# A change to a kernel

A Trainium2 kernel in raw Bass. Each change is traced through the code before it is run; then its result is given, and at the end why.

## The inputs

From the reference program:

~~~python
kernel_name = 'mk_macaron_d1_jaxref_r8_4b6b0a'
~~~

The reference program's inputs, by name, type and shape:

~~~text
L0_attn_x: float32 [1, 2048, 256]
L0_attn_w_project: float32 [768, 256]
L0_attn_w_out: float32 [256, 256]
L0_ffn_gate_W_packed: int32 [2048, 128]
L0_ffn_gate_scales: float32 [2048, 8]
L0_ffn_up_W_packed: int32 [2048, 128]
L0_ffn_up_scales: float32 [2048, 8]
L0_ffn_down_W_packed: int32 [256, 1024]
L0_ffn_down_scales: float32 [256, 64]
~~~

## The kernel

This version passes the check below. Parts that the changes do not touch are left out, as marked.

~~~python
import concourse.bass as bass
from concourse import mybir
from contextlib import ExitStack
def macaron_block(nc, x, w_project, w_out, gate_packed, gate_scales, up_packed, up_scales,
                  down_packed, down_scales, out):
    f32, f16, i32 = mybir.dt.float32, mybir.dt.float16, mybir.dt.int32
    ALU, ACT, AX = mybir.AluOpType, mybir.ActivationFunctionType, mybir.AxisListType
    P = 128
    T, D = x.shape[1], x.shape[2]
    F = gate_packed.shape[0]
    BLK = D // gate_scales.shape[1]
    HEADS, HD = 16, D // 16
    TT = T // P
    CT = 512
    NCH = T // CT
    TPC = CT // P
    NT = F // P
    KT = D // P
    NJ = NT // 2
    EPS = 1e-5
    GH = 4
    NG = HEADS // GH
    NPAIR = HEADS // 2
    BIG = 30000.0
    MSCALE = 256.0
    MSCALE_PAIR = 0x5C005C00
    EXP_SCALE = float(HD) ** -0.5
    X_POW, W_POW, P_POW, V_POW = 11, 12, 14, 6
    I_POW = -8
    FP4_POW = 14
    ctx = ExitStack()
    with ctx:
        def sb(name, shape, dt):
            return ctx.enter_context(nc.sbuf_tensor(name, shape, dt))
        def sem(name):
            return ctx.enter_context(nc.semaphore(name))
        xres = sb("xres", [P, TT * D], f32)
        yn = sb("yn", [P, TPC, D], f32)
        xT = sb("xT", [P, 2, 2, KT, CT], f16)
        wg = sb("wg", [P, 2, KT, F], f16)
        wu = sb("wu", [P, 2, KT, F], f16)
        wd = sb("wd", [P, NT, 2 * D], f16)
        wp = sb("wp", [P, 2, KT, 3 * D], f16)
        wo = sb("wo", [P, KT, 2 * D], f16)
        v1 = sb("v1", [P, TT, HEADS, HD + 1], f32)
        ident = sb("ident", [P, P], f32)
        big_id = sb("big_id", [P, P], f16)
        tri_a = sb("tri_a", [P, P], f16)
        tri_b = sb("tri_b", [P, P], f16)
        zero_rows = sb("zero_rows", [2, P], f16)
        sg = sb("sg", [P, NT, D // BLK], f32)
        su = sb("su", [P, NT, D // BLK], f32)
        sd = sb("sd", [P, KT, F // BLK], f32)
        amax = sb("amax", [P, 5], f32)
        amax_all = sb("amax_all", [P, 5], f32)
        pow_r = sb("pow_r", [P, 5], f32)
        pow_i = sb("pow_i", [P, 5], f32)
        mul_w = sb("mul_w", [P, 5], f32)
        gelu_in = sb("gelu_in", [P, 1], f32)
        kappa = sb("kappa", [P, 1], f32)
        s_down = sb("s_down", [P, 1], f32)
        s_qk = sb("s_qk", [P, 1], f32)
        s_out = sb("s_out", [P, 1], f32)
        tmp1 = sb("tmp1", [P, 1], f32)
        stats = sb("stats", [P, TPC, 6], f32)
        mv = sb("mv", [P, TPC, 2], f32)
        neg_mean = sb("neg_mean", [P, TPC], f32)
        rstd = sb("rstd", [P, TPC], f32)
        minus_half = sb("minus_half", [P, TPC], f32)
        half_sum = sb("half_sum", [P, 2, D], f32)
        m_part = sb("m_part", [P, 2, 2, 16], f32)
        m_split = sb("m_split", [P, 2, 2, 2, 8], f16)
        m_rows = sb("m_rows", [32, 2, P], f16)
        ident16 = sb("ident16", [P, P], f16)
        att = sb("att", [P, 2, D], f32)
        attT = sb("attT", [P, 2, 2, KT, P], f16)
        recip = sb("recip", [P, 2, HEADS], f32)
        oT = sb("oT", [P, NG, CT], f32)
        qreg = sb("qreg", [P, 2, 2, NPAIR, CT], f16)
        kreg = sb("kreg", [P, NPAIR, T], f16)
        wreg = sb("wreg", [P, 8, CT], f32)
        qflat = qreg[:, :, :, :, :].rearrange("p c h a t -> p (c h a t)")
        inter = qflat.rearrange("p (s n t) -> p s n t", s=2, n=NT)
        kflat = kreg[:, :, :].rearrange("p a t -> p (a t)").bitcast(i32)
        gate_nat, up_nat, down_nat = (kflat[:, k * 2048:(k + 1) * 2048] for k in range(3))
        proj_nat = kflat[:, 6144:6144 + 1536].bitcast(f32)
        out_nat = kflat[:, 7680:8192].bitcast(f32)
        code_pair = [[oT[:, 2 * k + m, :].bitcast(i32) for m in range(2)] for k in range(2)]
        v_flat = v1[:, :, :, :].rearrange("p a h e -> p (a h e)")
        vals = [v_flat[:, 1024 * k:1024 * (k + 1)] for k in range(4)]
        gelu_ring = wreg[:, 0:3, :]
        prod_ring = wreg[:, 3:6, :]
        qk_flat = wreg[:, :, :].bitcast(f16).rearrange("p a b -> p (a b)")\
            .rearrange("p (r s m t) -> p r s m t", r=2, s=2, m=4)
        qk_dram = nc.dram_tensor("qk_split", [2, 4, P, T], f16, kind="Internal").ap()
        ps = ctx.enter_context(nc.psum_tensor("ps", [P, 8 * 512], f32))
        def bank(b, n=512, at=0):
            return ps[:, 512 * b + at:512 * b + at + n]
        s_scales, s_packed = sem("scales_in"), [sem(f"packed_in{k}") for k in range(3)]
        s_proj_in, s_out_in = sem("proj_in"), sem("w_out_in")
        s_x = [sem(f"x_in{k}") for k in range(NCH)]
        s_const = sem("constants")
        s_pool = sem("pool_step")
        s_dve = sem("dve_step")
        s_amax, s_amax_all = sem("amax"), sem("amax_all")
        s_scaled = sem("scales_scaled")
        s_code = sem("codes_decoded")
        s_vals = sem("weights_decoded")
        s_wt = sem("weights_transposed")
        s_wh, s_wl = sem("weights_high"), sem("weights_low")
        s_stats, s_yn = sem("stats_ready"), sem("normalised")
        s_xt, s_xh, s_xl = sem("x_transposed"), sem("xT_high"), sem("xT_low")
        s_gate, s_up = sem("gate_products"), sem("up_products")
        s_gelu, s_prod = sem("gelu_done"), sem("product_done")
        s_ihigh, s_inter = sem("inter_high"), sem("inter_ready")
        s_down_done, s_half, s_resid = sem("down_products"), sem("residual_half"), sem("residual_done")
        s_qk_ps, s_v_ps = sem("qk_products"), sem("v_products")
        s_qkh, s_qkl, s_v = sem("qk_high"), sem("qk_low"), sem("v_ready")
        s_qk_out, s_ones = sem("qk_in_dram"), sem("key_ones")
        s_kstack = [sem(f"key_stacks_in{k}") for k in range(NCH)]
        s_qstack = [sem(f"query_stacks_in{k}") for k in range(NCH)]
        s_qzero = sem("query_stacks_zeroed")
        s_slot, s_slot_read = sem("slot_written"), sem("slot_read")
        s_mneg = sem("maxima_ready")
        s_mdma = [sem("max_rows_in0"), sem("max_rows_in1")]
        s_score, s_p, s_pv, s_o = sem("scores"), sem("probs"), sem("pv_done"), sem("o_read")
        s_store = sem("stored")
        block = ctx.enter_context(nc.Block())
        NPIECE = 4
        pieces = [(m, q) for q in range(NPIECE) for m in range(2)] + [(2, q) for q in range(NPIECE)]
        groups = [(("gate", "up", "down")[m], 2 * q + a) for m, q in pieces for a in range(2)] + \
                 [("proj", j) for j in range(3)] + [("out", 0)]
        W_BANKS = 2
        FIRST_PIECES = 2
        behind = [[] for _ in range(NT)]
        for p, n in zip(range(FIRST_PIECES, 3 * NPIECE), (0, 1, 3, 4, 6, 8, 9, 10, 11, 12)):
            behind[n] += [2 * p, 2 * p + 1]
        behind[13] += [6 * NPIECE, 6 * NPIECE + 1]
        behind[14] += [6 * NPIECE + 2, 6 * NPIECE + 3]
        POWER_TILE, PROJ_TILE = 3, 6
        DECODE_AHEAD = 4
        LEAD = 1700
        steps = [(NG * c + g, c, g, j) for c in range(NCH) for g in range(NG) for j in range(TPC * (c + 1))]
        first_step = {}
        for t, (n, _, _, _) in enumerate(steps):
            first_step.setdefault(n, t)
        NGRP = NG * NCH
        def max_units(c, g):
            units = []
            for q in range(TPC):
                i = TPC * c + q
                n = P * (i + 1)
                if n <= 512:
                    for h in (0, 2):
                        units.append(([(h, i, 0, n), (h + 1, i, 0, n)], n, (0, q, h, 2)))
                else:
                    for h in range(GH):
                        units.append(([(h, i, 0, min(n, 1024))], min(n, 1024), (0, q, h, 1)))
                    if n > 1536:
                        for h in range(GH):
                            units.append(([(h, i, 1024, n)], n - 1024, (1, q, h, 1)))
                    elif n > 1024:
                        for h in (0, 2):
                            units.append(([(h, i, 1024, n), (h + 1, i, 1024, n)], n - 1024, (1, q, h, 2)))
            return units
        def columns(unit):
            return sum(k1 - k0 for _, _, k0, k1 in unit[2][0]) + 128
        def step_columns(t):
            _, c, _, j = steps[max(t, 0)]
            return min(CT, P * (TPC * (c + 1) - j)) + 128
        plan = {t: [] for t in range(-1, len(steps) + 1)}
        for n in range(NGRP):
            c, g = n // NG, n % NG
            units = [("unit", n, u) for u in max_units(c, g)]
            start, end = (end if n else 0), first_step[n]
            while sum(step_columns(k) for k in range(end, first_step[n])) < LEAD:
                end -= 1
            todo, done, t = sum(columns(u) for u in units), 0, start
            room = [step_columns(k) for k in range(start, end)]
            for u in units:
                while n and t < end - 1 and sum(room[:t + 1 - start]) * todo <= done * sum(room):
                    t += 1
                plan[max(t, -1) if n else -1].append(u)
                done += columns(u)
            plan[max(end - 1, -1)].append(("negate", n, None))
            plan[max(end, 0) if n else -1].append(("rows", n, None))
        first = plan[-1].index(("negate", 0, None))
        own_units, later = plan[-1][:first], [u for u in plan[-1][first + 1:] if u != ("rows", 0, None)]
        early = [own_units[2 * m:2 * m + 2] for m in range(4)]
        early[3].append(("negate", 0, None))
        early += [[("rows", 0, None)]] + [[] for _ in range(TPC - 1)]
        for k, u in enumerate(later):
            early[4 + TPC * k // len(later)].append(u)
        plan[-1] = [u for stage in early for u in stage]
        for c in range(NCH):
            for q in range(TPC):
                i = TPC * c + q
                for stage, kind in enumerate(("o", "split", "project")):
                    if c < NCH - 1:
                        plan[first_step[NG * (c + 1)] + 2 + q + stage].append((kind, i, None))
        for k in range(TPC + 2):
            for stage, kind in ((2, "project"), (1, "split"), (0, "o")):
                if 0 <= k - stage < TPC:
                    plan[len(steps)].append((kind, TPC * (NCH - 1) + k - stage, None))
        LN_STEP = first_step[NG + 1] + 1
        plan[LN_STEP].append(("statistics", 2 * NCH, None))
        plan[LN_STEP + 3].append(("transpose", 2 * NCH, None))
        in_slots = [(kind, n) for t in sorted(plan) for kind, n, _ in plan[t] if kind not in ("negate", "statistics")]
        place = {item: k + 1 for k, item in enumerate(in_slots) if item[0] != "unit"}
        score_bank, last_in_bank, user = [], [], {}
        for b in range(GH * len(steps)):
            k = b - GH * first_step[NGRP - 1]
            score_bank.append(b % 3 if k < 0 else (0, 1, 2, 4, 5, 6, 7)[k % 7])
            last_in_bank.append(user.get(score_bank[b]))
            user[score_bank[b]] = b
        @block.sync
        def _(sp):
# ... lines 218 to 221 left out
            sp.dma_start(sd[:, :, :], down_scales.rearrange("(k p) b -> p k b", p=P)).then_inc(s_scales, 16)
            for k, (dst, src) in enumerate(((gate_nat, gate_packed), (up_nat, up_packed))):
                sp.dma_start(dst.rearrange("p (j r) -> p j r", j=NJ),
                             src.rearrange("(j p two) c -> p j (two c)", p=P, two=2)).then_inc(s_packed[k], 16)
# ... lines 226 to 231 left out
            def stack_source(c, m0, half, part):
                return qk_dram[part, m0:m0 + 2, :, CT * c:CT * (c + 1)]\
                    .rearrange("m (p a d) t -> a d (m p) t", a=2, d=HD)[half]
            def load_keys(c, which):
                for k in which:
                    half, row = k // 3, k % 3
                    r = 64 * half + HD * row
                    sp.dma_start(kreg[r:r + HD, :, CT * c:CT * (c + 1)],
                                 stack_source(c, 2, half, (0, 0, 1)[row])).then_inc(s_kstack[c], 16)
            def load_queries(c):
                if c >= 2:
                    sp.wait_ge(s_score, GH * first_step[NG * (c - 1)])
                for half in range(2):
                    for row in range(3):
                        r = 64 * half + HD * row
                        sp.dma_start(qreg[r:r + HD, c % 2, half, :, :],
                                     stack_source(c, 0, half, (0, 1, 0)[row])).then_inc(s_qstack[c], 16)
                    if c >= 2:
                        r = 64 * half + 3 * HD
                        sp.dma_start(qreg[r:r + 2, c % 2, half, :, :].rearrange("r a (q t) -> r (a q) t", t=P),
                                     zero_rows[:, :].unsqueeze(1).to_broadcast([2, NPAIR * TPC, P]))\
                          .then_inc(s_qstack[c], 16)
            sp.wait_ge(s_ones, 1)
            for c in range(NCH):
                cols = slice(CT * c, CT * (c + 1))
                sp.wait_ge(s_qkl, 4 * c + 4)
                sp.dma_start(qk_dram[:, :, :, cols].rearrange("s m p t -> p s m t"),
# ... lines 259 to 266 left out
            for n in range(NGRP):
                c, g = n // NG, n % NG
                sp.wait_ge(s_slot_read, place['rows', n])
                for a in range(2):
                    r = 64 * a + 3 * HD
                    dst = qreg[r:r + 2, c % 2, a, 2 * g:2 * g + 2, :].rearrange("r a t -> r (a t)")
                    sp.dma_start(dst.rearrange("r (k q) -> r k q", q=P),
                                 m_rows[16 * a:16 * a + 16, n % 2, :]).then_inc(s_mdma[n % 2], 16)
# ... lines 275 to 278 left out
            for c in range(NCH):
                sp.wait_ge(s_resid, 1 + TPC * (NCH + c + 1))
                sp.dma_start(out[0, CT * c:CT * (c + 1), :].rearrange("(n p) d -> p n d", p=P),
                             xres[:, TPC * D * c:TPC * D * (c + 1)].rearrange("p (n d) -> p n d", d=D))\
                  .then_inc(s_store, 16)
            sp.wait_ge(s_store, 16 * NCH)
        def normalise(pool, own, job, chunk):
            pool.wait_ge(s_stats, job + 1)
            own(pool.tensor_scalar(neg_mean[:, :], mv[:, :, 0], -1.0, None, ALU.mult))
            own(pool.tensor_scalar(rstd[:, :], mv[:, :, 1], EPS, 2.0 ** (-2 * X_POW), ALU.add, ALU.mult))
            own(pool.tensor_tensor(rstd[:, :], rstd[:, :], minus_half[:, :], ALU.pow))
            if job:
                pool.wait_ge(s_xt, job)
            for n in range(TPC):
                last = pool.tensor_scalar(yn[:, n, :], xres[:, D * (TPC * chunk + n):D * (TPC * chunk + n + 1)],
                                          neg_mean[:, n:n + 1], rstd[:, n:n + 1], ALU.add, ALU.mult)
            last.then_inc(s_yn, 1)
        @block.gpsimd
        def _(pool):
            step = [0]
            def own(ins):
                ins.then_inc(s_pool, 1)
                step[0] += 1
                pool.wait_ge(s_pool, step[0])
            own(pool.memset(ident[:, :], 0.0))
            pool.affine_select(out=ident[:, :], in_=ident[:, :], compare_op=ALU.not_equal, fill=1.0,
                               base=0, pattern=[[-1, P]], channel_multiplier=1).then_inc(s_const, 1)
            own(pool.memset(minus_half[:, :], -0.5))
            own(pool.memset(ident16[:, :], 0.0))
            own(pool.affine_select(out=ident16[:, :], in_=ident16[:, :], compare_op=ALU.not_equal, fill=1.0,
                                   base=0, pattern=[[-1, P]], channel_multiplier=1))
            def all_reduce(k, cols):
                pool.wait_ge(s_amax, k)
                pool.partition_all_reduce(amax_all[:, cols], amax[:, cols], P, bass.bass_isa.ReduceOp.max)\
                    .then_inc(s_amax_all, 1)
            all_reduce(1, slice(0, 3))
            pool.wait_ge(s_scaled, 1)
            def decoded(n):
                m, q = pieces[n]
                pool.wait_ge(s_code, n + 1)
                if n >= 4:
                    pool.wait_ge(s_wt, 2 * (n - 4) + 2)
                rows = 4 if m < 2 else KT
                codes = [c.bitcast(f16).rearrange("p (r j two) -> p r j two", r=rows, two=2)[:, :, :, 1]
                         for c in code_pair[n % 2]]
                scales = (sg[:, 4 * q:4 * q + 4, :], su[:, 4 * q:4 * q + 4, :], sd[:, :, 16 * q:16 * q + 16])[m]
                for k in range(2):
                    dst = vals[n % 4].rearrange("p (r k j) -> p r k j", r=rows, k=2)[:, :, k, :]\
                        .rearrange("p r (b e) -> p r b e", e=BLK // 2)
                    last = pool.tensor_tensor(
                        dst, codes[k].rearrange("p r (b e) -> p r b e", e=BLK // 2),
                        scales.unsqueeze(3).to_broadcast(list(dst.shape)), ALU.mult)
                last.then_inc(s_vals, 1)
            for n in range(6):
                decoded(n)
                if n == 1:
                    normalise(pool, own, 0, 0)
            for n in range(NT):
                pool.wait_ge(s_ihigh, n + 1)
                pool.tensor_tensor(inter[:, 1, n, :], prod_ring[:, n % 3, :], inter[:, 0, n, :],
                                   ALU.subtract).then_inc(s_inter, 1)
                if behind[n] and behind[n][0] // 2 + DECODE_AHEAD < 3 * NPIECE:
                    decoded(behind[n][0] // 2 + DECODE_AHEAD)
                if n == POWER_TILE - 1:
                    all_reduce(2, slice(3, 5))
                if n == PROJ_TILE:
                    pool.wait_ge(s_scaled, 2)
                    pool.tensor_scalar(proj_nat, proj_nat, mul_w[:, 3:4], None, ALU.mult)
                    pool.tensor_scalar(out_nat, out_nat, mul_w[:, 4:5], None, ALU.mult).then_inc(s_scaled, 1)
                if n == 12:
                    normalise(pool, own, 1, 1)
            pool.memset(tri_a[:, :], -BIG)
            pool.memset(tri_b[:, :], -BIG)
            pool.memset(zero_rows[:, :], 0.0)
            own(pool.memset(big_id[:, :], 0.0))
            pool.affine_select(out=big_id[:, :], in_=big_id[:, :], compare_op=ALU.not_equal, fill=BIG,
                               base=0, pattern=[[-1, P]], channel_multiplier=1)
            pool.affine_select(out=tri_a[:, :], in_=tri_a[:, :], compare_op=ALU.is_gt, fill=0.0,
                               base=0, pattern=[[-1, P]], channel_multiplier=1)
            last = pool.affine_select(out=tri_b[:, :], in_=tri_b[:, :], compare_op=ALU.is_gt, fill=0.0,
                                      base=0, pattern=[[1, P]], channel_multiplier=-1)
            last.then_inc(s_const, 1)
            pool.wait_ge(s_const, 2)
            pool.wait_ge(s_wt, len(groups))
            pool.memset(v1[:, :, :, :], 1.0)
            pool.memset(kflat, MSCALE_PAIR).then_inc(s_ones, 1)
            pool.wait_ge(s_ones, 1)
            for job in range(2, 3 * NCH):
                normalise(pool, own, job, job % NCH)
                if job == NCH + 1:
                    pool.wait_ge(s_down_done, 1 + TPC * NCH)
                    pool.memset(qflat.bitcast(i32), 0).then_inc(s_qzero, 1)
                    pool.wait_ge(s_qzero, 1)
        def w_bank(k):
            return bank(4 + k % W_BANKS)
        def group_banks(k):
            kind, j = groups[k]
            src = w_bank(k).rearrange("p (k n) -> p k n", k=KT)
            if kind in ("gate", "up", "proj"):
                w = {"gate": wg, "up": wu, "proj": wp}[kind]
                return src, [w[:, s, :, 256 * j:256 * j + 256] for s in range(2)]
            w, a = (wd, 2 * j) if kind == "down" else (wo, 0)
            return src, [w[:, a:a + 2, D * s:D * s + D] for s in range(2)]
        def down_bank(n):
            return bank(4 + n % 2)
        XT_BANKS = ps[:, 6 * 512:8 * 512].rearrange("p (k t) -> p k t", k=KT)
        def copy_o(act, n, t):
            c, g = n // NG, n % NG
            if c and g == 0:
                act.wait_ge(s_slot, place["o", TPC * c - 1])
            act.wait_ge(s_pv, t)
            act.activation(oT[:, g, :], bank(3), ACT.Copy).then_inc(s_o, 1)
        @block.scalar
        def _(act):
            for k in range(NCH):
                if k == 1:
                    act.wait_ge(s_packed[1], 16)
                act.dma_start(xres[:, TPC * D * k:TPC * D * (k + 1)].rearrange("p (n d) -> p n d", d=D),
                              x[0, CT * k:CT * (k + 1), :].rearrange("(n p) d -> p n d", p=P)).then_inc(s_x[k], 16)
            act.sem_inc(s_gelu, 1)
            def weights_high(k):
                src, (high, _) = group_banks(k)
                act.wait_ge(s_wt, k + 1)
                act.activation(high, src, ACT.Copy).then_inc(s_wh, 1)
            def x_high(job, buf=0):
                act.wait_ge(s_xt, job + 1)
                act.activation(xT[:, buf, 0, :, :], XT_BANKS, ACT.Copy).then_inc(s_xh, 1)
            def ffn_chunk(cc, job, first=False):
                for n in range(NT):
                    act.wait_ge(s_gate, cc * NT + (n + 1))
                    act.wait_ge(s_prod, cc * NT + (1 if n < 3 else n - 1))
                    act.activation(gelu_ring[:, n % 3, :], bank(n % 2), ACT.Gelu_apprx_tanh,
                                   scale=gelu_in[:, 0:1]).then_inc(s_gelu, 1)
                    for k in behind[n] if first else ():
                        weights_high(k)
                if job is not None:
                    x_high(job)
            for k in range(2 * FIRST_PIECES):
                weights_high(k)
                if k == 3:
                    x_high(0)
            ffn_chunk(0, 1, first=True)
            with act.Fori(1, NCH - 1) as c:
                ffn_chunk(c, c + 1)
# ... lines 423 to 437 left out
            act.wait_ge(s_qk_out, 16 * NCH)
            for t, (n, c, g, j) in enumerate(steps):
                if n and t == first_step[n]:
                    read_o = (n - 1, t)
                else:
                    read_o = None
                q0 = max(0, P * (j - TPC * c))
                for h in range(GH):
                    b = GH * t + h
                    act.wait_ge(s_score, b + 1)
                    if b >= 8:
                        act.wait_ge(s_pv, (b - 8) // GH + 1)
                    act.activation(wreg[:, b % 8, 0:CT - q0], bank(score_bank[b], CT - q0), ACT.Exp,
                                   scale=EXP_SCALE).then_inc(s_p, 1)
                if read_o is not None:
                    copy_o(act, *read_o)
            copy_o(act, NGRP - 1, len(steps))
            ffn_chunk(NCH, 2 * NCH + 1)
            with act.Fori(1, NCH - 1) as c:
# ... lines 457 to 459 left out
        def _(dve):
            step = [0]
            def own(ins):
                ins.then_inc(s_dve, 1)
                step[0] += 1
                dve.wait_ge(s_dve, step[0])
            dve.sem_inc(s_prod, 1)
            dve.sem_inc(s_resid, 1)
            dve.wait_ge(s_scales, 48)
            for k, s in enumerate((sg, su, sd)):
                last = dve.tensor_reduce(amax[:, k:k + 1], s[:, :, :].rearrange("p a b -> p (a b)"), AX.X,
                                         ALU.max, apply_absolute_value=True)
            last.then_inc(s_amax, 1)
            def statistics(chunk, n):
                dve.bn_stats(stats[:, n, :], xres[:, bass.ds(chunk * (TPC * D) + n * D, D)]).then_inc(s_dve, 1)
            def aggregate():
                for n in range(TPC):
                    last = dve.bn_aggr(mv[:, n, :], stats[:, n, :])
                last.then_inc(s_stats, 1)
            def weights_low(k):
                src, (high, low) = group_banks(k)
                dve.wait_ge(s_wh, k + 1)
                dve.tensor_tensor(low, src, high, ALU.subtract).then_inc(s_wl, 1)
            def decode(n):
# ... lines 484 to 487 left out
                if m < 2:
                    w = nat[:, 512 * q:512 * q + 512]
                else:
                    w = nat.rearrange("p (k c) -> p k c", k=KT)[:, :, 256 * q:256 * q + 256]
                def like(t):
                    return t if m < 2 else t.rearrange("p (k c) -> p k c", k=KT)
                if n >= 2:
                    dve.wait_ge(s_vals, n - 1)
# ... lines 496 to 504 left out
            def powers(cols, power):
                r, i = pow_r[:, cols], pow_i[:, cols]
                own(dve.tensor_scalar(r, amax_all[:, cols], 2.0 ** -60, None, ALU.max))
                own(dve.tensor_scalar(r.bitcast(i32), r.bitcast(i32), 0x7F800000, None, ALU.bitwise_and))
                own(dve.tensor_scalar(i.bitcast(i32), r.bitcast(i32), -1.0, float(254 << 23), ALU.mult, ALU.add))
                own(dve.tensor_scalar(mul_w[:, cols], i, 2.0 ** power, None, ALU.mult))
            dve.wait_ge(s_amax_all, 1)
            powers(slice(0, 3), W_POW + FP4_POW)
            for k, s in enumerate((sg, su, sd)):
                last = dve.tensor_scalar(s[:, :, :], s[:, :, :], mul_w[:, k:k + 1], None, ALU.mult)
            last.then_inc(s_scaled, 1)
# ... lines 516 to 528 left out
            def projections_powers():
                dve.wait_ge(s_amax_all, 2)
                powers(slice(3, 5), P_POW)
                dve.tensor_scalar(s_qk[:, :], pow_r[:, 3:4], 2.0 ** (-X_POW - P_POW), None, ALU.mult)
                dve.tensor_scalar(s_out[:, :], pow_r[:, 3:4], pow_r[:, 4:5], 2.0 ** (-V_POW - P_POW),
                                  ALU.mult, ALU.mult).then_inc(s_scaled, 1)
            def x_low(job, buf=0):
                dve.wait_ge(s_xh, job + 1)
                dve.tensor_tensor(xT[:, buf, 1, :, :], XT_BANKS, xT[:, buf, 0, :, :], ALU.subtract).then_inc(s_xl, 1)
            FFN_STEPS = TPC
            def ffn_chunk(cc, c, job, chunk, base=None, first=False, rest=()):
                def low(n):
                    if first:
                        return
                    dve.wait_ge(s_ihigh, cc * NT + (n + 1))
                    dve.tensor_tensor(inter[:, 1, n, :], prod_ring[:, n % 3, :], inter[:, 0, n, :],
                                      ALU.subtract).then_inc(s_inter, 1)
                dve.wait_ge(s_down_done, cc * TPC + 1)
                for n in range(NT):
# ... lines 548 to 551 left out
                    dve.scalar_tensor_tensor(out=prod_ring[:, n % 3, :], in0=bank(2 + n % 2),
                                             scalar=kappa[:, 0:1], in1=gelu_ring[:, n % 3, :],
                                             op0=ALU.mult, op1=ALU.mult).then_inc(s_prod, 1)
                    if job is not None and n == 4 + TPC:
                        dve.wait_ge(s_dve, step[0] if base is None else base + TPC)
                    if n:
                        low(n - 1)
                    dve.wait_ge(s_prod, cc * NT + (n + 2))
                    dve.tensor_copy(inter[:, 0, n, :], prod_ring[:, n % 3, :]).then_inc(s_ihigh, 1)
                    if job is not None and 4 <= n < 4 + TPC:
                        if n == 4:
                            dve.wait_ge(s_yn, job)
                        statistics(chunk, n - 4)
                        if base is None:
                            step[0] += 1
                    if job is not None and n == 4 + TPC:
                        aggregate()
                    for u in rest[n:n + 1]:
# ... lines 570 to 577 left out
                low(NT - 1)
                if job is not None:
                    x_low(job)
                for n in range(TPC):
                    dve.wait_ge(s_down_done, cc * TPC + (n + 2))
# ... lines 583 to 598 left out
            dve.wait_ge(s_proj_in, 16)
            dve.tensor_reduce(amax[:, 3:4], proj_nat, AX.X, ALU.max, apply_absolute_value=True)
            dve.wait_ge(s_out_in, 16)
            dve.tensor_reduce(amax[:, 4:5], out_nat, AX.X, ALU.max,
                              apply_absolute_value=True).then_inc(s_amax, 1)
            decode(5)
            for k in range(1, NCH):
# ... lines 606 to 613 left out
            def maxima(kind, n, unit):
# ... lines 615 to 663 left out
                elif kind == "rows":
                    if n >= 2:
                        dve.wait_ge(s_mdma[r], 16 * 2 * (n // 2))
                    dve.tensor_copy(m_rows[:, r, :], ps[0:32, 512 * at:512 * at + P // 2].bitcast(f16))\
                       .then_inc(s_slot_read, 1)
                else:
                    _, width, (part, q, h, cnt) = unit
                    if cnt == 2:
                        src = ps[:, 512 * at:512 * at + 1024].rearrange("p (a n) -> p a n", a=2)[:, :, 0:width]
                    else:
                        src = ps[:, 512 * at:512 * at + width].rearrange("p (a n) -> p a n", a=1)
                    col = 8 * (h % 2) + TPC * (h // 2) + q
# ... lines 676 to 701 left out
            dve.memset(bank(3), 0.0).then_inc(s_o, 1)
            for t in range(len(steps)):
                for u in plan[t]:
                    maxima(*u)
            dve.wait_ge(s_slot_read, len(in_slots) - len(plan[len(steps)]))
            ffn_chunk(NCH, 0, 2 * NCH + 1, 1, rest=plan[len(steps)])
            dve.wait_ge(s_slot_read, len(in_slots))
            with dve.Fori(1, NCH - 1) as c:
                ffn_chunk(c + NCH, c, c + (2 * NCH + 1), c + 1, (c - 1) * FFN_STEPS + step[0])
            ffn_chunk(2 * NCH - 1, NCH - 1, None, None, None)
        @block.tensor
        def _(pe):
            pe.sem_inc(s_down_done, 1)
            pe.wait_ge(s_const, 1)
            def transpose_weights(k):
                kind, j = groups[k]
                dst = w_bank(k)
                if kind in ("gate", "up", "down"):
                    n = k // 2
                    pe.wait_ge(s_vals, n + 1)
                else:
                    pe.wait_ge(s_scaled, 3)
                if k >= W_BANKS:
                    pe.wait_ge(s_wl, k - W_BANKS + 1)
                for a in range(2):
                    for kt in range(KT):
# ... lines 728 to 733 left out
                        elif kind == "proj":
                            v = proj_nat.rearrange("p (m j k) -> p m j k", m=6, k=2)
                            src, at = v[:, 2 * j + a, :, kt], D * kt + P * a
                        else:
                            v = out_nat.rearrange("p (m k j) -> p m k j", m=2, k=2)
                            src, at = v[:, a, kt, :], D * kt + P * a
                        last = pe.transpose(dst[:, at:at + P], src, ident[:, :])
                last.then_inc(s_wt, 1)
            def transpose_x(job):
                pe.wait_ge(s_yn, job + 1)
                for n in range(TPC):
                    v = yn[:, n, :].rearrange("p (j k) -> p j k", k=KT)
                    for kt in range(KT):
                        last = pe.transpose(XT_BANKS[:, kt, P * n:P * n + P], v[:, :, kt], ident[:, :])
                last.then_inc(s_xt, 1)
            def three_passes(dst, w, cols, buf=0):
                for kt in range(KT):
                    pe.matmul(dst, w[:, 0, kt, cols], xT[:, buf, 0, kt, :], start=(kt == 0), stop=False)
                    pe.matmul(dst, w[:, 0, kt, cols], xT[:, buf, 1, kt, :], start=False, stop=False)
                    last = pe.matmul(dst, w[:, 1, kt, cols], xT[:, buf, 0, kt, :], start=False, stop=(kt == KT - 1))
                return last
            def ffn_chunk(cc, job_here, job, first=False, rest=()):
                pe.wait_ge(s_xl, job_here + 1)
                for n in range(NT):
                    cols = slice(P * n, P * n + P)
                    if first:
                        pe.wait_ge(s_wl, groups.index(("up", n // 2)) + 1)
                    pe.wait_ge(s_gelu, cc * NT + (1 if n < 2 else n))
                    three_passes(bank(n % 2), wg, cols).then_inc(s_gate, 1)
                    pe.wait_ge(s_prod, cc * NT + (1 if n < 2 else n))
                    three_passes(bank(2 + n % 2), wu, cols).then_inc(s_up, 1)
                    for k in behind[n] if first else ():
                        transpose_weights(k)
                    for u in rest[n:n + 1]:
                        planned(*u)
                if rest:
                    pe.wait_ge(s_slot_read, len(in_slots))
                if job is not None:
                    transpose_x(job)
                if first:
                    pe.wait_ge(s_wl, len(groups))
                for m in range(TPC):
                    pe.wait_ge(s_resid, cc * TPC + (1 if m < 2 else m))
                    tok = slice(P * m, P * m + P)
                    for n in range(NT):
# ... lines 779 to 784 left out
            for k in range(2 * FIRST_PIECES):
                transpose_weights(k)
                if k == 3:
                    transpose_x(0)
            ffn_chunk(0, 0, 1, first=True)
            with pe.Fori(1, NCH - 1) as c:
                ffn_chunk(c, c, c + 1)
            ffn_chunk(NCH - 1, NCH - 1, NCH)
            slot = [0]
            def planned(kind, n, unit):
# ... lines 795 to 815 left out
                elif kind == "transpose":
                    pe.wait_ge(s_yn, n + 1)
                    for m in range(TPC):
                        v = yn[:, m, :].rearrange("p (j k) -> p j k", k=KT)
                        for kt in range(KT):
                            last = pe.transpose(bank(at + kt, P, P * m), v[:, :, kt], ident[:, :])
                elif kind == "rows":
                    pe.wait_ge(s_mneg, n + 1)
                    last = pe.transpose(ps[0:32, 512 * at:512 * at + P // 2].bitcast(f16),
                                        m_split[:, n % 2, :, :, :].rearrange("p a s k -> p (a s k)"), ident16[:, :])
                else:
                    if g == 0 and unit[2][1:3] == (0, 0) and unit[2][0] == 0:
                        pe.wait_ge(s_kstack[c], 16 * 6)
                        pe.wait_ge(s_qstack[c], 16 * (6 if c < 2 else 8))
                    for k, (h, i, k0, k1) in enumerate(unit[0]):
                        pair = 2 * g + h // 2
                        for m in range(k0, k1, 512):
                            w = min(512, k1 - m)
                            dst = bank(at + k + (m - k0) // 512, w)
                            diag = P * i - m
                            q0 = P * (i - TPC * c)
                            last = pe.matmul(dst, qreg[:, c % 2, h % 2, pair, q0:q0 + P], kreg[:, pair, m:m + w],
                                             start=True, stop=not 0 <= diag < w)
                            if 0 <= diag < w:
                                last = masked(dst[:, diag:diag + P], tri_a)
                last.then_inc(s_slot, 1)
                slot[0] += 1
            def masked(dst, tri):
                return pe.matmul(dst, tri[:, :], big_id[:, :], start=False, stop=True)
            def scores(t, h):
                n, c, g, j = steps[t]
                b = GH * t + h
                if last_in_bank[b] is not None:
                    pe.wait_ge(s_p, last_in_bank[b] + 1)
                elif score_bank[b] > 3:
                    pe.wait_ge(s_slot_read, len(in_slots) - len(plan[len(steps)]))
                pair = 2 * g + h // 2
                q0 = max(0, P * (j - TPC * c))
                dst = bank(score_bank[b], CT - q0)
                diag = j >= TPC * c
                last = pe.matmul(dst, kreg[:, pair, P * j:P * j + P], qreg[:, c % 2, h % 2, pair, q0:CT],
                                 start=True, stop=not diag)
                if diag:
                    last = masked(dst[:, 0:P], tri_b)
                last.then_inc(s_score, 1)
            def weighted_values(t):
                n, c, g, j = steps[t]
                q0 = max(0, P * (j - TPC * c))
                if j == 0:
                    pe.wait_ge(s_o, n + 1)
                for h in range(GH):
                    b = GH * t + h
                    pe.wait_ge(s_p, b + 1)
                    last = pe.matmul(bank(3, CT - q0, q0)[32 * h:32 * h + HD + 1, :], v1[:, j, GH * g + h, :],
                                     wreg[:, b % 8, 0:CT - q0], start=(j == 0), stop=(j == TPC * (c + 1) - 1))
                last.then_inc(s_pv, 1)
            for c in range(NCH):
                pe.wait_ge(s_xl, NCH + c + 1)
                if c == NCH - 1:
                    pe.wait_ge(s_const, 2)
                    pe.wait_ge(s_resid, 1 + TPC * NCH)
                for m in range(4):
                    if 4 * c + m >= 2:
                        pe.wait_ge(s_qkl, 4 * c + m - 1)
                    three_passes(bank(m % 2), wp, slice(P * m, P * m + P), c % 2).then_inc(s_qk_ps, 1)
                    if c == NCH - 1:
                        for u in early[m]:
                            planned(*u)
                if c < NCH - 1:
                    transpose_x(NCH + c + 1)
                for n in range(TPC):
                    if TPC * c + n >= 2:
                        pe.wait_ge(s_v, TPC * c + n - 1)
                    dst, tok = bank(2 + n % 2, D), slice(P * n, P * n + P)
                    for kt in range(KT):
                        cols = slice(2 * D, 3 * D)
                        pe.matmul(dst, xT[:, c % 2, 0, kt, tok], wp[:, 0, kt, cols], start=(kt == 0), stop=False)
                        pe.matmul(dst, xT[:, c % 2, 0, kt, tok], wp[:, 1, kt, cols], start=False, stop=False)
                        last = pe.matmul(dst, xT[:, c % 2, 1, kt, tok], wp[:, 0, kt, cols], start=False,
                                         stop=(kt == KT - 1))
                    last.then_inc(s_v_ps, 1)
                    if c == NCH - 1:
                        for u in early[4 + n]:
                            planned(*u)
            pe.wait_ge(s_qkl, 4 * NCH)
            pe.wait_ge(s_v, TT)
            for t in range(len(steps)):
                if t == first_step[steps[t][0]]:
                    n = steps[t][0]
                    pe.wait_ge(s_mdma[n % 2], 16 * 2 * (n // 2 + 1))
                parts = [lambda: (scores(t, 0), scores(t, 1)), lambda: scores(t, 2), lambda: scores(t, 3)]
                if t:
                    parts.insert(2, lambda: weighted_values(t - 1))
                for k, part in enumerate(parts):
                    part()
                    for u in plan[t][len(plan[t]) * k // len(parts):len(plan[t]) * (k + 1) // len(parts)]:
                        planned(*u)
            weighted_values(len(steps) - 1)
            pe.wait_ge(s_p, GH * len(steps))
            pe.wait_ge(s_o, 1 + NGRP)
            ffn_chunk(NCH, 2 * NCH, 2 * NCH + 1, rest=plan[len(steps)])
            with pe.Fori(1, NCH - 1) as c:
                ffn_chunk(c + NCH, c + 2 * NCH, c + (2 * NCH + 1))
            ffn_chunk(2 * NCH - 1, 3 * NCH - 1, None)
_INS = ["L0_attn_x", "L0_attn_w_project", "L0_attn_w_out", "L0_ffn_gate_W_packed", "L0_ffn_gate_scales",
        "L0_ffn_up_W_packed", "L0_ffn_up_scales", "L0_ffn_down_W_packed", "L0_ffn_down_scales"]
def kernel(**inputs):
# ... lines 923 to 928 left out
    for name in _INS:
        a = _np.ascontiguousarray(inputs[name])
        arrays[f"in_{name}"] = a
        args.append(nc.dram_tensor(f"in_{name}", a.shape, _mybir.dt.from_np(a.dtype), kind="ExternalInput").ap())
    shape = inputs["L0_attn_x"].shape
    args.append(nc.dram_tensor("out_x", shape, _mybir.dt.float32, kind="ExternalOutput").ap())
# ... lines 935 to 938 left out
~~~

## The check

Each version is built for the chip and then run in the instruction-level simulator with its race detector on. The run must end, and the outputs must be finite and agree with the reference within bounds. A version can fail by a data race, a semaphore race, a deadlock, NaN or inf, wrong values, a read of memory that it has not written, or a refusal by the build. The simulator fills memory that was never written with NaN and refuses most reads of bytes that still belong to an earlier tile.

## Change 1, to the kernel above

~~~diff
--- before.py
+++ after.py
@@ -46,7 +46,6 @@
         ident = sb("ident", [P, P], f32)
         big_id = sb("big_id", [P, P], f16)
         tri_a = sb("tri_a", [P, P], f16)
-        tri_b = sb("tri_b", [P, P], f16)
         zero_rows = sb("zero_rows", [2, P], f16)
         sg = sb("sg", [P, NT, D // BLK], f32)
         su = sb("su", [P, NT, D // BLK], f32)
@@ -123,6 +122,7 @@
         s_slot, s_slot_read = sem("slot_written"), sem("slot_read")
         s_mneg = sem("maxima_ready")
         s_mdma = [sem("max_rows_in0"), sem("max_rows_in1")]
+        s_cut = sem("diagonal_probs_cut")
         s_score, s_p, s_pv, s_o = sem("scores"), sem("probs"), sem("pv_done"), sem("o_read")
         s_store = sem("stored")
         block = ctx.enter_context(nc.Block())
@@ -348,16 +348,12 @@
                 if n == 12:
                     normalise(pool, own, 1, 1)
             pool.memset(tri_a[:, :], -BIG)
-            pool.memset(tri_b[:, :], -BIG)
             pool.memset(zero_rows[:, :], 0.0)
             own(pool.memset(big_id[:, :], 0.0))
             pool.affine_select(out=big_id[:, :], in_=big_id[:, :], compare_op=ALU.not_equal, fill=BIG,
                                base=0, pattern=[[-1, P]], channel_multiplier=1)
             pool.affine_select(out=tri_a[:, :], in_=tri_a[:, :], compare_op=ALU.is_gt, fill=0.0,
-                               base=0, pattern=[[-1, P]], channel_multiplier=1)
-            last = pool.affine_select(out=tri_b[:, :], in_=tri_b[:, :], compare_op=ALU.is_gt, fill=0.0,
-                                      base=0, pattern=[[1, P]], channel_multiplier=-1)
-            last.then_inc(s_const, 1)
+                               base=0, pattern=[[-1, P]], channel_multiplier=1).then_inc(s_const, 1)
             pool.wait_ge(s_const, 2)
             pool.wait_ge(s_wt, len(groups))
             pool.memset(v1[:, :, :, :], 1.0)
@@ -369,6 +365,15 @@
                     pool.wait_ge(s_down_done, 1 + TPC * NCH)
                     pool.memset(qflat.bitcast(i32), 0).then_inc(s_qzero, 1)
                     pool.wait_ge(s_qzero, 1)
+                if job == 2 * NCH:
+                    for t, (_, c, _, j) in enumerate(steps):
+                        if j >= TPC * c:
+                            for h in range(GH):
+                                b = GH * t + h
+                                p_diag = wreg[:, b % 8, 0:P]
+                                pool.wait_ge(s_p, b + 1)
+                                pool.affine_select(out=p_diag, in_=p_diag, compare_op=ALU.is_ge, fill=0.0, base=0,
+                                                   pattern=[[1, P]], channel_multiplier=-1).then_inc(s_cut, 1)
         def w_bank(k):
             return bank(4 + k % W_BANKS)
         def group_banks(k):
@@ -852,12 +857,8 @@
                 pair = 2 * g + h // 2
                 q0 = max(0, P * (j - TPC * c))
                 dst = bank(score_bank[b], CT - q0)
-                diag = j >= TPC * c
-                last = pe.matmul(dst, kreg[:, pair, P * j:P * j + P], qreg[:, c % 2, h % 2, pair, q0:CT],
-                                 start=True, stop=not diag)
-                if diag:
-                    last = masked(dst[:, 0:P], tri_b)
-                last.then_inc(s_score, 1)
+                pe.matmul(dst, kreg[:, pair, P * j:P * j + P], qreg[:, c % 2, h % 2, pair, q0:CT],
+                          start=True, stop=True).then_inc(s_score, 1)
             def weighted_values(t):
                 n, c, g, j = steps[t]
                 q0 = max(0, P * (j - TPC * c))
@@ -865,7 +866,10 @@
                     pe.wait_ge(s_o, n + 1)
                 for h in range(GH):
                     b = GH * t + h
-                    pe.wait_ge(s_p, b + 1)
+                    if j >= TPC * c:
+                        pe.wait_ge(s_cut, GH * sum(k >= TPC * a for _, a, _, k in steps[:t]) + h + 1)
+                    else:
+                        pe.wait_ge(s_p, b + 1)
                     last = pe.matmul(bank(3, CT - q0, q0)[32 * h:32 * h + HD + 1, :], v1[:, j, GH * g + h, :],
                                      wreg[:, b % 8, 0:CT - q0], start=(j == 0), stop=(j == TPC * (c + 1) - 1))
                 last.then_inc(s_pv, 1)
~~~

### Trace

1. The hunks in order.
- Hunk 1 drops SBUF tensor `tri_b` (f16, [128,128]).
- Hunk 2 adds semaphore `s_cut`.
- Hunk 3 removes the pool memset and `affine_select` of `tri_b`, and moves the `s_const` increment onto the `tri_a` select.
- Hunk 4 adds, inside the pool's job loop under `job == 2 * NCH`, waits on `s_p` and in-place selects on `wreg[:, b % 8, 0:P]`, each incrementing `s_cut`.
- Hunk 5 drops the mask matmul from `scores`; `s_score` now rides on the plain matmul.
- Hunk 6 makes `weighted_values` wait on `s_cut` for diagonal steps and on `s_p` otherwise.

2. Sizes are needed first. `kreg` holds `NPAIR * T` f16 values per partition, and `out_nat` ends at i32 index 8192, so 8·T/2 = 8192 and T = 2048. Then `TT` = 16, `NCH` = 4, `TPC` = 4 and `NG` = 4. `proj_nat` has 1536 values, which is 3D·D/128, so D = 256, HD = 16 and KT = 2. Chunk 0 has 4 groups of 4 steps, t = 0..15. Chunk 1 groups have 8 steps each, so `first_step[4]` = 16 and `first_step[5]` = 24. `LN_STEP` = 25.

3. Does anything still use `tri_b`? Its readers were `scores` and its own fill, both removed. `masked` is still called with `tri_a` in `planned`. No stale name remains in the printed lines.

4. Does `s_const` still reach 2? The `ident` select gives 1 and the `tri_a` select gives the second. The pool's `wait_ge(s_const, 2)` and the tensor engine's wait are both met. Does that increment cover the `big_id` select issued just before? Each Q7 core handles its own 16 partitions in turn, the `tri_a` select completes only when all eight have signalled, and it follows `big_id` on every core. That question closes on the Trainium skill's GPSIMD account of completion.

5. Is the new select legal and correctly oriented? `wreg` is f32 in SBUF, so GpSimd may read and write it; no PSUM operand is involved. The scores tile has keys on partitions and queries on the free axis, starting at q0 = P·(j − TPC·c) for a diagonal step. Those first 128 columns are exactly the diagonal block. The predicate is column − partition >= 0, which keeps query >= key. With fill 0.0 the other weights vanish, which matches the former large negative addend under `Exp`.

6. Is the slot protected around the select? ACT writes `wreg[:, b % 8]` and increments `s_p`; the pool waits `s_p >= b + 1`. The matmul waits for `s_cut`. ACT's reuse at b + 8 waits `s_pv`, which is behind the matmul, which is behind the select. For a wide diagonal tile the matmul also reads columns past 128; those are ordered through s_p → pool → s_cut.

7. Does the `s_cut` count agree on both sides? The tensor engine waits for 4·(diagonal steps before t) + h + 1. The pool increments once per head of each diagonal step, in `steps` order. At t = 0, h = 0 the value is 1; at t = 1, h = 0 it is 5. At t = 16 (c = 1, j = 0) the wait is on `s_p`; at t = 20 (j = 4) it is 16·4 + 1 = 65. The last diagonal step is number 64, ending at 256. The counts agree.

8. When does the pool reach the first select? The loop body runs `normalise(pool, own, job, job % NCH)` first, and only afterwards tests `if job == 2 * NCH:`. So `normalise` of job 8 must finish before the first cut. Its first line is `pool.wait_ge(s_stats, job + 1)`, that is `s_stats >= 9`. Its `s_xt >= 8` wait concerns transposes 0..7, which precede the attention steps.

9. Who brings `s_stats` to 9? Jobs 0..4 get statistics around the first FFN and jobs 5..7 with the projections. The ninth is `plan[LN_STEP].append(("statistics", 2 * NCH, None))`, run by the vector engine at t = 25. It normalises chunk 0 after attention, whose items `("o"/"split"/"project", i)` sit in `plan[18]` to `plan[23]`. It therefore comes after all of chunk 0's attention.

10. Can the tensor engine get there without any cut? At t = 1 `parts` is scores 0 and 1, scores 2, `weighted_values(0)`, scores 3. In `weighted_values(0)`, n = 0 and j = 0; the `s_o >= 1` wait is met by the vector memset of bank 3. Step 0 has c = 0, j = 0, and `0 >= 0` selects `pe.wait_ge(s_cut, 1)`. The tensor queue stops there, before later score steps and before every slot planned for t = 2 and beyond.

11. Can the vector engine still run ahead to t = 25? Its stream executes `plan[t]` in order: units, rows, o and project items between 2 and 24 consume what `planned` writes into slots on the tensor engine. The exact wait inside `maxima` is left out. The data dependence is plain nonetheless: the `rows` branch copies PSUM that a transpose wrote, and the chunk-0 residual comes from `project` matmuls that the tensor engine has not issued. The passing version ran with a race detector, so those reads must be ordered after `s_slot`. The tensor engine sits at `s_cut` with those slots unwritten.

12. Does ACT offer a way around? `copy_o(0)` waits `s_pv` >= 4, which `weighted_values` alone increments; `s_pv` is still 0. The exps up to b = 6 finish, so `s_p` is at 7, but the pool is not yet looking at it. Nothing on ACT raises `s_stats` or `s_cut`.

13. The cycle is therefore: tensor at `s_cut >= 1` needs the pool's select; the pool at `s_stats >= 9` needs the vector engine's statistics at t = 25; the vector engine needs slots that the tensor engine issues after its blocked wait. The order is fixed by program text on each queue, so no schedule avoids it.

14. Weighing: mask direction, count arithmetic and slot reuse hold. The one fault is the placement of the cut loop behind job 8's `normalise`, certain on every run and met at the first weighted-value step. The forecast is a run that never ends.

Verdict before the run: it deadlocks (chance of passing: 3 in 100).

### Result

The version deadlocked.

~~~text
DeadlockException: Deadlock detected!
simulate(): machine quiescent with 48 timeline(s) still parked — deadlock:
  core 0 I-115: parked on SemWait { wait: SyncWait { sync_type: semaphore, id: 152, ant_name: Some("slot_read"), wait_mode: sem_ge_imm, wait_value: Some(27), wait_reg: None }, receive_overhead_ns: 0 }
  core 0 I-1302: parked on SemWait { wait: SyncWait { sync_type: semaphore, id: 157, ant_name: Some("scores"), wait_mode: sem_ge_imm, wait_value: Some(8), wait_reg: None }, receive_overhead_ns: 8 }
  core 0 I-396: parked on SemWait { wait: SyncWait { sync_type: semaphore, id: 121, ant_name: Some("stats_ready"), wait_mode: sem_ge_imm, wait_value: Some(9), wait_reg: None }, receive_overhead_ns: 35 }
  core 0 I-4294: parked on SemWait { wait: SyncWait { sync_type: semaphore, id: 151, ant_name: Some("slot_written"), wait_mode: sem_ge_imm, wait_value: Some(25), wait_reg: None }, receive_overhead_ns: 7 }
[cut]
~~~

## Trying a fix

Step 13 of the trace found it. `stats_ready` at 9 is the pool's wait in job 8's `normalise`; `scores` at 8 is ACT at b = 7, behind the tensor engine. The slots (`slot_written` 25) stall likewise. The printed message is cut before any line for `s_cut`.

~~~diff
--- before.py
+++ after.py
@@ -360,5 +360,17 @@
             pool.memset(kflat, MSCALE_PAIR).then_inc(s_ones, 1)
             pool.wait_ge(s_ones, 1)
+            def cut(t0, t1):
+                for t in range(t0, t1):
+                    _, c, _, j = steps[t]
+                    if j >= TPC * c:
+                        for h in range(GH):
+                            b = GH * t + h
+                            p_diag = wreg[:, b % 8, 0:P]
+                            pool.wait_ge(s_p, b + 1)
+                            pool.affine_select(out=p_diag, in_=p_diag, compare_op=ALU.is_ge, fill=0.0, base=0,
+                                               pattern=[[1, P]], channel_multiplier=-1).then_inc(s_cut, 1)
             for job in range(2, 3 * NCH):
+                if job == 2 * NCH:
+                    cut(0, LN_STEP)
                 normalise(pool, own, job, job % NCH)
                 if job == NCH + 1:
@@ -367,12 +379,5 @@
                     pool.wait_ge(s_qzero, 1)
                 if job == 2 * NCH:
-                    for t, (_, c, _, j) in enumerate(steps):
-                        if j >= TPC * c:
-                            for h in range(GH):
-                                b = GH * t + h
-                                p_diag = wreg[:, b % 8, 0:P]
-                                pool.wait_ge(s_p, b + 1)
-                                pool.affine_select(out=p_diag, in_=p_diag, compare_op=ALU.is_ge, fill=0.0, base=0,
-                                                   pattern=[[1, P]], channel_multiplier=-1).then_inc(s_cut, 1)
+                    cut(LN_STEP, len(steps))
         def w_bank(k):
             return bank(4 + k % W_BANKS)
~~~

Cuts through t = 23 now precede job 8, so the vector engine can reach its statistics at t = 25. Job 8 precedes the cuts from t = 28, so the transpose planned at t = 28 gets `s_yn` 9 before `weighted_values(28)`, issued at t = 29. The 256 increments keep their order. Remaining risks are left-out waits and `Exp` of unmasked scores, whose large values the select should discard. Success is likely. Chance of passing: 86 in 100.

The patched version passed the check.

The run confirms that splitting the cuts around job 8's `normalise` removes the deadlock, and that the outputs stay within bounds with the unmasked `Exp`; the patched version was not run on a chip. The patch cures the fault and keeps the whole change. No step from t = 24 to 27 is diagonal, so no cut is due between the last cut before job 8 and the first one after it. No other printed place needs mending.

## Why change 1 failed

The deciding rule comes from the code: an in-order queue blocked on a wait cannot issue the later increment that the waited-for producer needs. Before the change no weighted-value step waited for work that stands behind job 8's `normalise` in the pool's queue, since the tensor engine masked the scores with `tri_b`; the pool could wait in that `normalise` while attention went on, up to the transpose planned at t = 28, which needs its `s_yn` increment. A chip would hang too, because each wait is fixed by program order; not run.

The trace in hindsight. The forecast was right. Steps 8 to 10 decided it, and step 13 closed the cycle. Step 11 rested partly on the left-out wait in `maxima`, inferring it from the data dependence; the vector engine is likely the one parked on `slot_written`, which supports it. The mask direction and slot reuse were not tested by the deadlocked run, but the patched version passed with the same select and the same `s_cut` waits.

To carry over. When work that another engine needs early is added to an existing in-order queue, list the waits already ahead of its insertion point and check that none depends, through the consumer, on the new work itself.
